# A change to a kernel

A Trainium2 kernel in raw Bass. Each change is traced through the code before it is run; then its result is given, and at the end why.

## The inputs

The reference program's inputs, by name, type and shape:

~~~text
L0_attn_x: float32 [8, 256, 256]
L0_attn_qkv_w: float32 [768, 256]
L0_attn_qkv_norm_w: float32 [256]
L0_attn_proj_w: float32 [256, 256]
L0_attn_proj_norm_w: float32 [256]
L0_attn_norm_w: float32 [256]
L0_attn_s: float32 [16]
L0_ffn_gate_w: float32 [256, 64]
L0_ffn_bias: float32 [64]
L0_ffn_w_gate: float32 [64, 256, 96]
L0_ffn_w_up: float32 [64, 256, 96]
L0_ffn_w_down: float32 [64, 96, 256]
L0_ffn_ws_gate: float32 [256, 96]
L0_ffn_ws_up: float32 [256, 96]
L0_ffn_ws_down: float32 [96, 256]
L0_c: float32 [8, 256]
L0_wmod: float32 [256, 1536]
~~~

## The kernel

This version passes the check below. Parts that the changes do not touch are left out, as marked.

~~~python
from contextlib import ExitStack
import concourse.bass as bass
from concourse import mybir
ALU = mybir.AluOpType
ACT = mybir.ActivationFunctionType
F32 = mybir.dt.float32
BF16 = mybir.dt.bfloat16
U32 = mybir.dt.uint32
AX_X = mybir.AxisListType.X
RADD = bass.bass_isa.ReduceOp.add
P = 128
B, N, C = 8, 256, 256
HEADS, HD = 16, 16
T = 128
NT = N // T
KC = C // P
HPJ = HEADS // KC
E, TOPK, F = 64, 6, 96
G, KG = 8, 4
EG = E // G
CAP = 2 * (256 * TOPK // E)
SLOTS = 64
ROWS = E * SLOTS
KEYS = C + E
TKEY = KEYS
ROWW = 324
TOKENS = B * N
SIDES = 2
YROWS = SIDES * TOKENS
FAR = 16384
PAIRS = E // 2
RING = 16
WBUF = 8
OBUF = 4
XBUF = 8
QUADS = RING // 2
NBUF = 2
EPS_F = 1.1920928955078125e-07
EPS_LN = 1e-5
EPS_O = 1e-6
ROUTE_SCALE = 2.5
MAGIC = 12582912.0
ROUTE_STEPS = 17
OUT = -1.0e30
PICK = -2.0e30
def spread(ap, at, n):
    dims = [list(d) for d in ap.ap]
    dims.insert(at, [0, n])
    return bass.AP(ap.tensor, ap.offset, dims)
def seen(eng, sem, count):
    if isinstance(count, int) and count <= 0:
        return
    eng.wait_ge(sem, count)
def adaln_attention_moe(nc, x, qkv_w, qkv_norm_w, proj_w, proj_norm_w, norm_w, s, gate_w, bias,
                        w_gate, w_up, w_down, ws_gate, ws_up, ws_down, c, wmod, out):
    with ExitStack() as ctx:
        def sb(name, shape, dt=F32):
            return ctx.enter_context(nc.sbuf_tensor(name, shape, dt))
        def sem(name):
            return ctx.enter_context(nc.semaphore(name))
        rows_dram = nc.dram_tensor("rows_dram", [ROWS, ROWW], F32, kind="Internal").ap()
        y_dram = nc.dram_tensor("y_dram", [YROWS + P, C], F32, kind="Internal").ap()
        mod_dram = nc.dram_tensor("mod_dram", [B, 4 * C], F32, kind="Internal").ap()
        ident = sb("ident", [P, P])
        upper = sb("upper", [P, P], BF16)
        ones_bf = sb("ones_bf", [P, P], BF16)
        half_exp = sb("half_exp", [P, 2, 2])
        diff = sb("diff", [P, T])
        t_left = sb("t_left", [P, 1])
        part_ix = sb("part_ix", [P, 1], U32)
        part_bit = sb("part_bit", [P, 1], U32)
        y_zeros = sb("y_zeros", [P, C])
        side_base = sb("side_base", [P, SIDES // 2])
        no_token = sb("no_token", [P, 1])
        token_key = sb("token_key", [P, B * NT])
        trow = sb("trow", [P, T])
        decay = sb("decay", [P, 4, KC, 2, T])
        s_row = sb("s_row", [P, HEADS])
        s_part = sb("s_part", [P, KC])
        neg_s = sb("neg_s", [P, HEADS])
        neg_s_part = sb("neg_s_part", [P, KC])
        lam_q = sb("lam_q", [P, KC, T])
        lam_rev = sb("lam_rev", [P, HEADS])
        even_odd = sb("even_odd", [P, 2])
        head_block = sb("head_block", [P, P])
        w_qkv = sb("w_qkv", [P, KC, 3 * C])
        w_proj = sb("w_proj", [P, KC, C])
        norm_cols = sb("norm_cols", [P, 3, KC])
        q_scale = sb("q_scale", [P, 2, KC])
        stat_w = sb("stat_w", [P, KC, 2])
        gate_sb = sb("gate_sb", [P, KC, E])
        ws_gu = sb("ws_gu", [P, KC, 2, F])
        ws_d = sb("ws_d", [F, C])
        bias_row = sb("bias_row", [P, E])
        row_base = sb("row_base", [P, E])
        mod_cols = sb("mod_cols", [P, 4, B])
        abs_sum = sb("abs_sum", [P, 2])
        abs_all = sb("abs_all", [P, 2])
        w_mean = sb("w_mean", [P, 2])
        w_inv = sb("w_inv", [P, 2])
        c_sb = sb("c_sb", [B, C])
        c_sig = sb("c_sig", [B, C])
        c_cols = sb("c_cols", [P, KC, B])
        mod_rows = sb("mod_rows", [B, 4 * C])
        xa = sb("xa", [P, NT, C])
        xres = sb("xres", [P, NT, C])
        mod_b = [sb(f"mod_b{i}", [P, 3, C]) for i in range(2)]
        gb_all = sb("gb_all", [P, B, C])
        mod_cur = [sb(f"mod_cur{i}", [P, 4]) for i in range(2)]
        bn1 = sb("bn1", [P, NT, 6])
        mv1 = sb("mv1", [P, NT, 2])
        ve1 = sb("ve1", [P, NT])
        rstd1 = sb("rstd1", [P, NT])
        z1 = sb("z1", [P, NT, C])
        hT = sb("hT", [P, KC, N])
        hsq = sb("hsq", [P, KC, N])
        rr_t = sb("rr_t", [P, NT])
        rr2 = sb("rr2", [P, NT])
        a16 = [sb(f"a16_{i}", [P, NT]) for i in range(2)]
        qT = sb("qT", [P, KC, N])
        k_eo = [sb(f"k_eo{i}", [P, KC, N]) for i in range(2)]
        v_eo = [sb(f"v_eo{i}", [P, NT, HEADS // 2, 2, HD]) for i in range(2)]
        v_full = sb("v_full", [P, C])
        k_lam = sb("k_lam", [P, C])
        q_lam = sb("q_lam", [P, KC, T])
        state = sb("state", [P, KC, P])
        scm = sb("scm", [P, 4, KC, 2, T])
        oT = sb("oT", [P, NT, KC, T])
        osq = sb("osq", [P, NT, KC, T])
        fin = sb("fin", [P, 5, NT])
        fac = sb("fac", [P, NT])
        attn = sb("attn", [P, NT, C])
        x2 = [sb(f"x2_{i}", [P, NT, C]) for i in range(2)]
        bn2 = sb("bn2", [P, NT, 6])
        mv2 = sb("mv2", [P, NT, 2])
        ve2 = sb("ve2", [P, NT])
        rstd2 = sb("rstd2", [P, NT])
        z2 = sb("z2", [P, NT, C])
        h2s = sb("h2s", [P, NT, C])
        h2row = [sb(f"h2row{i}", [P, NT, ROWW]) for i in range(2)]
        h2T = sb("h2T", [P, KC, N])
        pre = sb("pre", [P, B * NT, C])
        r_exp = sb("r_exp", [P, NT, E])
        r_den = sb("r_den", [P, NT, E])
        r_sig = sb("r_sig", [P, NT, E])
        r_sc = sb("r_sc", [P, NT, E])
        g_top = sb("g_top", [P, NT * G, 8])
        g_sum = sb("g_sum", [P, NT, 2 * G])
        g_best = sb("g_best", [P, NT, 8])
        g_rep = sb("g_rep", [P, NT, 2 * G])
        g_pick = sb("g_pick", [P, NT, G])
        g_pen = sb("g_pen", [P, NT, G])
        e_val = sb("e_val", [P, NT, E])
        e_best = sb("e_best", [P, NT, 8])
        e_rep = sb("e_rep", [P, NT, E])
        sel = sb("sel", [P, NT, E])
        sel_bf = sb("sel_bf", [P, NT, E], BF16)
        carry = sb("carry", [P, NT, E], BF16)
        w_raw = sb("w_raw", [P, NT, E])
        w_sum = sb("w_sum", [P, NT])
        w_rec = sb("w_rec", [P, NT])
        keep = sb("keep", [P, NT, E])
        row_key = sb("row_key", [P, NT, E])
        key = sb("key", [P, NT, E])
        top_key = sb("top_key", [P, NT, 8])
        slot_ix = [sb(f"slot_ix{i}", [P, NT, 8], U32) for i in range(2)]
        s_exp = sb("s_exp", [F, N])
        s_gu = sb("s_gu", [F, N])
        s_h = sb("s_h", [F, N])
        sh_g = sb("sh_g", [P, NT, C])
        egu = sb("egu", [P, QUADS, 2, 4, KC, F])
        ed = sb("ed", [F, QUADS, 4, C])
        pad = sb("pad", [P, 1])
        pool_pad = sb("pool_pad", [P, 5])
        wcol = [sb(f"wcol{i}", [P, 1]) for i in range(WBUF)]
        y_row = [sb(f"y_row{i}", [P, 1], U32) for i in range(WBUF)]
        spare = scm[:].rearrange("p r j q t -> p (r j q t)")
        row_bufs = [h[:] for h in h2row] + [spare[:, NT * ROWW * i:NT * ROWW * (i + 1)].rearrange("p (n c) -> p n c", n=NT)
                            for i in range(XBUF // 2 - 2)]
        xr = [row_bufs[i // 2][:, i % 2] for i in range(XBUF)]
        xt = [attn[:, i].rearrange("p (k r) -> p k r", k=KC) for i in range(NBUF)]
        e_exp = [z1[:, i, 0:F] for i in range(NBUF)]
        e_gu = [z2[:, i, 0:F] for i in range(NBUF)]
        e_h = [h2s[:, i, 0:F] for i in range(NBUF)]
        e_ht = [s_h[:, 0:P], s_h[:, P:N]]
        e_out = ([oT[:, i].rearrange("p j t -> p (j t)") for i in range(NT)]
                 + [osq[:, i].rearrange("p j t -> p (j t)") for i in range(OBUF - NT)])
        flat = egu[:].rearrange("p a g e k f -> p (a g e k f)")
        qkv_raw = flat[:, 0:6 * C].rearrange("p (a c) -> p a c", a=6)
        proj_raw = flat[:, 6 * C:8 * C].rearrange("p (a c) -> p a c", a=2)
        wmod_sb = flat[:, 8 * C:20 * C].rearrange("p (k n) -> p k n", k=2)
        abs_rows, sign_rows = h2s[0:B], z2[0:B]
        zeros = scm[:].rearrange("p r j q t -> p (r j q t)")[:, 0:4 * ROWW]
        y_in = [flat[:, SIDES * NT * C * b:SIDES * NT * C * (b + 1)].rearrange("p (a i c) -> p a i c", a=SIDES, c=C)
                for b in range(B)]
        ps_s = ctx.enter_context(nc.psum_tensor("ps_s", [P, 4, 512], F32))
        ps_o = ctx.enter_context(nc.psum_tensor("ps_o", [P, 512], F32))
        ps_a = ctx.enter_context(nc.psum_tensor("ps_a", [P, 512], F32))
        ps_b = ctx.enter_context(nc.psum_tensor("ps_b", [P, 512], F32))
        ps_c = ctx.enter_context(nc.psum_tensor("ps_c", [P, 512], F32))
        e_xt = [ps_a[:, 0:C], ps_b[:, 0:C]]
        e_gups = [ps_s[:, i, 0:2 * F] for i in range(NBUF)]
        e_hts = [ps_s[0:F, NBUF + i, 0:P] for i in range(NBUF)]
        e_dn = [ps_c[:, 0:C], ps_o[:, 0:C]]
        names = """
        prologue_step ln1_step ln2_step silu_step slot_step factor_step route ld_small ld_norms ld_c ld_wmod ld_qkvw
        ld_projw ld_gate ld_shared ld_xa ld_xres ld_modb0 ld_modb1 ld_gb e_free st_fill ld_xr0 ld_xr1 ld_xr2 ld_xr3 st_mod st_zero st_rows0 st_rows1 st_put0 st_put1
        st_put2 st_put3 st_out c_zero c_fill c_shape c_neg c_decay0 c_decay c_lam c_misc q_abs
        q_all q_tern q_tp q_sc q_w m_exp m_silu m_tp m_ct m_mm m_cols m_rows0 m_rows ln1_ve ln1_rstd
        z1_ready xt_done mod_cur_ready hT_ready hsq_ready q_done q_taken k_done k_taken v_done
        v_taken kt_done rr_a rr2_ready a16_ready klam_ready qlam_ready kv_done state_ready sc0 sc1
        mk0 mk1 pv0 pv1 o_taken os_done f1 f5 f_ready proj_done attn_ready x2_ready ln2_ve ln2_rstd
        z2_ready h2_mul h2_ready h2t_done h2T_ready lg_done lg_exp r1 selbf_ready w_ready
        carry_ready gu_done sg_exp sg1 sh_ready dn_done sh_gated pre_ready pos_done slots_ready xtp
        xt_taken wcol_ready gup ge_exp gh_ready htp ht_taken dnp e_evac settled put_step put_row
        y_sum y_gb y_out
        """.split() + [f"ld_quad{i}" for i in range(QUADS)] + [f"ld_y{b}" for b in range(B)]
        S = {n: sem(n) for n in names}
        block = ctx.enter_context(nc.Block())
        x_t = x.rearrange("b (i p) c -> b p i c", p=P)
        out_t = out.rearrange("b (i p) c -> b p i c", p=P)
        wg_v = w_gate.rearrange("(r e) (p k) f -> r p e k f", e=4, k=KC)
        wu_v = w_up.rearrange("(r e) (p k) f -> r p e k f", e=4, k=KC)
        wd_v = w_down.rearrange("(r e) f c -> r f e c", e=4)
        rows_v = rows_dram.rearrange("(r n p) c -> r p n c", p=P, n=2)
        fill_v = y_dram[0:YROWS].rearrange("(b p r) c -> b p (r c)", b=B, p=P).rearrange("b p (a n) -> b p a n", n=C)
        y_v = y_dram[0:YROWS].rearrange("(a b i p) c -> b p a i c", a=SIDES, b=B, p=P)
        def token_steps(eng, step):
            for s in range(3):
                step(s, s % 2, s // 2, max(s - 1, 0) // 2)
            with eng.Fori(0, (B - 4) // 2) as i:
                step(2 * i + 3, 1, i + 1, i + 1)
                step(2 * i + 4, 0, i + 2, i + 1)
            step(B - 1, 1, (B - 1) // 2, (B - 2) // 2)
            step(B, 0, B // 2, (B - 1) // 2)
            step(B + 1, 1, (B + 1) // 2, B // 2)
        def pair_steps(eng, step):
            for q in range(-1, 2):
                step(q, 0, q)
            turns = (PAIRS - 3) // RING
            with eng.Fori(0, turns) as i:
                for m in range(2, 2 + RING):
                    step(RING * i + m, i, m)
            for q in range(RING * turns + 2, PAIRS + 2):
                step(q, 0, q)
        def turn(i, m, n):
            return RING // n * i + m // n
        def before(v, start):
            return isinstance(v, int) and v < start
        def at_end(v, end):
            return isinstance(v, int) and v >= end
        @block.sync
        def _(sp):
            sp.dma_start(c_sb[:], c).then_inc(S["ld_c"], 16)
            sp.dma_start(s_row[:], spread(s, 0, P)).then_inc(S["ld_small"], 16)
            for j in range(KC):
                for a in range(HPJ):
                    sp.dma_start(s_part[HD * a:HD * a + HD, j:j + 1], spread(s[HPJ * j + a:HPJ * j + a + 1], 0, HD)
                                 ).then_inc(S["ld_small"], 16)
            sp.dma_start(xa[:], x_t[0]).then_inc(S["ld_xa"], 16)
            sp.dma_start(gate_sb[:], gate_w.rearrange("(k p) e -> p k e", p=P)).then_inc(S["ld_gate"], 16)
            sp.dma_start(ws_gu[:, :, 0], ws_gate.rearrange("(k p) f -> p k f", p=P)).then_inc(S["ld_shared"], 16)
            sp.dma_start(ws_gu[:, :, 1], ws_up.rearrange("(k p) f -> p k f", p=P)).then_inc(S["ld_shared"], 16)
            sp.dma_start(ws_d[:], ws_down).then_inc(S["ld_shared"], 16)
            sp.wait_ge(S["c_zero"], 1)
            sp.dma_start(rows_dram.rearrange("(p r) c -> p (r c)", p=P).rearrange("p (a n) -> p a n", n=4 * ROWW),
                         spread(zeros, 1, ROWS // P // 4)).then_inc(S["st_zero"], 16)
            sp.wait_ge(S["m_rows"], 1)
            sp.dma_start(mod_dram, mod_rows[:]).then_inc(S["st_mod"], 16)
            sp.wait_ge(S["st_mod"], 16)
            sp.dma_start(gb_all[:], spread(mod_dram[:, 3 * C:4 * C], 0, P)).then_inc(S["ld_gb"], 16)
            sp.wait_ge(S["q_tp"], 1)
            sp.wait_ge(S["m_mm"], 1)
            def load_quad(r, slot):
                sp.dma_start(egu[:, slot, 0], wg_v[r]).then_inc(S[f"ld_quad{slot}"], 16)
                sp.dma_start(egu[:, slot, 1], wu_v[r]).then_inc(S[f"ld_quad{slot}"], 16)
                sp.dma_start(ed[:, slot], wd_v[r]).then_inc(S[f"ld_quad{slot}"], 16)
            def step(s, par, h, hp):
                if at_end(s, B):
                    return
                if not at_end(s, B - 1):
                    sp.wait_ge(S["z1_ready"], s + 1)
                    sp.dma_start(xa[:], x_t[s + 1]).then_inc(S["ld_xa"], 16)
                seen(sp, S["h2_ready"], s - 1)
                sp.dma_start(mod_b[par][:].rearrange("p a c -> p (a c)"),
                             spread(mod_dram[s, 0:3 * C], 0, P)).then_inc(S[f"ld_modb{par}"], 16)
                if before(s, 3):
                    for r in range(QUADS * s // 3, QUADS * (s + 1) // 3):
                        load_quad(r, r)
                seen(sp, S["x2_ready"], s)
                sp.dma_start(xres[:], x_t[s]).then_inc(S["ld_xres"], 16)
            token_steps(sp, step)
            for par in range(2):
                sp.wait_ge(S[f"st_rows{par}"], 16 * B // 2 * NT * TOPK)
            def load_rows(d, buf):
                sp.dma_start(row_bufs[buf], rows_v[d]).then_inc(S[f"ld_xr{buf}"], 16)
            for d in range(XBUF // 2):
                load_rows(d, d)
            for d in range(XBUF // 2, PAIRS // 2):
                first = 2 * d - XBUF
                sp.wait_ge(S["xtp"], first + 2)
                sp.wait_ge(S["put_row"], first + 2)
                load_rows(d, d % (XBUF // 2))
                if first // 2 + QUADS < PAIRS // 2:
                    sp.wait_ge(S["dnp"], first + 2)
                    load_quad(first // 2 + QUADS, first // 2 % QUADS)
            for n in range(OBUF):
                sp.wait_ge(S[f"st_put{n}"], 16 * PAIRS // OBUF)
            for b in range(0, B, 2):
                for a in range(SIDES):
                    sp.dma_start(y_in[b][:, a], y_v[b][:, a]).then_inc(S[f"ld_y{b}"], 16)
            for b in range(B):
                sp.wait_ge(S["y_out"], b + 1)
                sp.dma_start(out_t[b], y_in[b][:, 0]).then_inc(S["st_out"], 16)
            sp.wait_ge(S["st_out"], 16 * B)
        @block.gpsimd
        def _(pool):
            g = nc.gpsimd
            last_row = g.to_reg(ROWS - 1)
            g.memset(zeros, 0.0).then_inc(S["c_zero"], 1)
            g.memset(ident[:], 0.0)
            g.memset(upper[:], 1.0)
            g.memset(head_block[:], 1.0)
            g.memset(half_exp[:, 0], -0.5)
            g.memset(half_exp[:, 1], 0.5)
            g.memset(y_zeros[:], 0.0)
            for i in range(2):
                g.memset(v_eo[i][:], 0.0)
            g.memset(carry[:], 0.0)
            g.memset(stat_w[:], 1.0)
            g.iota(part_ix[:], pattern=[[0, 1]], base=0, channel_multiplier=1)
            g.iota(t_left[:], pattern=[[0, 1]], base=T, channel_multiplier=-1, allow_small_or_imprecise_dtypes=True)
            g.iota(trow[:], pattern=[[1, T]], base=0, channel_multiplier=0, allow_small_or_imprecise_dtypes=True)
            g.iota(no_token[:], pattern=[[0, 1]], base=YROWS, channel_multiplier=1,
                   allow_small_or_imprecise_dtypes=True)
            g.iota(token_key[:], pattern=[[P, B * NT]], base=-FAR, channel_multiplier=1,
                   allow_small_or_imprecise_dtypes=True)
            for i in range(2):
                g.memset(h2row[i][:, :, TKEY + 1:ROWW], 0.0)
            g.iota(row_base[:], pattern=[[-SLOTS, E]], base=ROWS, channel_multiplier=0,
# ... lines 341 to 356 left out
            pool.wait_ge(S["c_decay0"], 1)
            dv = decay[:].rearrange("p r j q t -> p (r j q) t")
            g.affine_select(out=dv, in_=dv, pattern=[[0, HEADS], [1, T]], compare_op=ALU.is_ge, fill=0.0,
                            base=0, channel_multiplier=-1).then_inc(S["c_decay"], 1)
            def power(out_, in_, which, ready, done, n):
                pool.wait_ge(S[ready], n)
                g.tensor_tensor(out_, in_, half_exp[:, which], ALU.pow).then_inc(S[done], 1)
            def settle(at):
                return g.tensor_tensor(pool_pad[:, at:at + 1], half_exp[:, 0, 0:1], half_exp[:, 0, 0:1], ALU.add)
            def dispatch(b, par, tile):
                if tile == 0:
                    pool.wait_ge(S["slots_ready"], b + 1)
                    pool.wait_ge(S["w_ready"], b + 1)
                    pool.wait_ge(S["h2_ready"], b + 1)
                    settle(par)
                for j in range(TOPK):
                    g.indirect_dma_start(
                        out=rows_dram, out_offset=bass.IndirectOffsetOnAxis(ap=slot_ix[par][:, tile, j:j + 1], axis=0),
                        in_=h2row[par][:, tile, :], in_offset=None, bounds_check=last_row,
                        oob_is_err=False).then_inc(S[f"st_rows{par}"], 16)
# ... lines 377 to 405 left out
            def put(q):
# ... lines 407 to 410 left out
                settle(2).then_inc(S["put_step"], 1)
                before_it = q - SIDES // 2
                if before_it >= 0:
                    pool.wait_ge(S[f"st_put{before_it % OBUF}"], 16 * (before_it // OBUF + 1))
# ... lines 415 to 421 left out
        def _(act):
# ... lines 423 to 430 left out
            def copy(out_, in_, scale=1.0):
                return a.activation(out_, in_, ACT.Copy, scale=scale)
# ... lines 433 to 435 left out
            for h in range(HEADS):
                last = a.activation(decay[:, h % 8 // 2, h // 8, h % 2], diff[:], ACT.Exp, scale=neg_s[:, h:h + 1])
            last.then_inc(S["c_decay0"], 1)
            for j in range(KC):
# ... lines 440 to 454 left out
            def step(s, par, h, hp):
                has_prev = not before(s, 1) and not at_end(s, B + 1)
                cur = not at_end(s, B)
                if cur:
                    a.dma_start(fill_v[s], spread(y_zeros[:], 1, N * SIDES // P)).then_inc(S["st_fill"], 16)
                if cur:
                    act.wait_ge(S["q_done"], s + 1)
# ... lines 462 to 498 left out
            def load_y():
                for n in range(OBUF):
                    act.wait_ge(S[f"st_put{n}"], 16 * PAIRS // OBUF)
                for b in range(1, B, 2):
                    for i in range(SIDES):
                        a.dma_start(y_in[b][:, i], y_v[b][:, i]).then_inc(S[f"ld_y{b}"], 16)
            def pair_step(q, i, m):
                if not before(q, 0) and not at_end(q, PAIRS):
# ... lines 507 to 522 left out
        def _(dve):
            v = nc.vector
            def settle():
                v.memset(pad[:], 0.0)
            def norm_stats(b, x_, bn, mv, ve, pre_):
                for i in range(NT):
                    last = v.bn_stats(bn[:, i], x_[:, i])
                last.then_inc(S[pre_ + "_step"], 1)
                dve.wait_ge(S[pre_ + "_step"], 2 * b + 1)
                settle()
                for i in range(NT):
                    last = v.bn_aggr(mv[:, i], bn[:, i])
                last.then_inc(S[pre_ + "_step"], 1)
                dve.wait_ge(S[pre_ + "_step"], 2 * b + 2)
                v.tensor_scalar(ve[:], mv[:, :, 1], EPS_LN, None, ALU.add).then_inc(S[pre_ + "_ve"], 1)
            def norm_apply(b, x_, mv, rstd, z, pre_, z_sem):
                dve.wait_ge(S[pre_ + "_rstd"], b + 1)
                for i in range(NT):
                    last = v.tensor_scalar(z[:, i], x_[:, i], mv[:, i, 0:1], rstd[:, i:i + 1], ALU.subtract, ALU.mult)
                last.then_inc(S[z_sem], 1)
            def norm1_stats(b):
                dve.wait_ge(S["ld_xa"], 16 * (b + 1))
                norm_stats(b, xa, bn1, mv1, ve1, "ln1")
            def norm1_apply(b, par):
                seen(dve, S["xt_done"], b)
                norm_apply(b, xa, mv1, rstd1, z1, "ln1", "z1_ready")
                seen(dve, S["hsq_ready"], b - 1)
                v.tensor_copy(mod_cur[par][:], mod_cols[:, :, b]).then_inc(S["mod_cur_ready"], 1)
# ... lines 551 to 569 left out
            v.memset(ones_bf[:], 1.0)
            for i in range(SIDES // 2):
                for half in range(2):
                    v.memset(side_base[SLOTS * half:SLOTS * half + SLOTS, i:i + 1], float(FAR + (2 * i + half) * TOKENS))
# ... lines 574 to 593 left out
            dve.wait_ge(S["prologue_step"], 7)
            v.tensor_scalar(qkv_raw, qkv_raw, MAGIC, 1.0, ALU.subtract, ALU.min)
            v.tensor_scalar(proj_raw, proj_raw, MAGIC, 1.0, ALU.subtract, ALU.min).then_inc(S["prologue_step"], 1)
            dve.wait_ge(S["prologue_step"], 8)
            v.tensor_scalar(qkv_raw, qkv_raw, -1.0, None, ALU.max)
# ... lines 599 to 640 left out
            def state_block(b):
                dve.wait_ge(S["kv_done"], b + 1)
                seen(dve, S["pv1"], b)
                v.tensor_tensor(state[:], ps_b[:, 0:KC * P].rearrange("p (j m) -> p j m", j=KC),
                                spread(head_block[:], 1, KC), ALU.mult).then_inc(S["state_ready"], 1)
            def out_norms(b, par):
                dve.wait_ge(S["os_done"], b + 1)
                dve.wait_ge(S["a16_ready"], b + 1)
                v.scalar_tensor_tensor(out=fin[:, 1], in0=ps_o[:, 0:NT], scalar=1.0 / C, in1=a16[par][:],
                                       op0=ALU.mult, op1=ALU.mult).then_inc(S["f1"], 1)
                dve.wait_ge(S["f1"], b + 1)
                v.tensor_scalar(fin[:, 2], fin[:, 1], EPS_F * EPS_O, None, ALU.add).then_inc(S["factor_step"], 1)
                dve.wait_ge(S["factor_step"], 2 * b + 1)
                v.reciprocal(fin[:, 3], fin[:, 2]).then_inc(S["factor_step"], 1)
                dve.wait_ge(S["factor_step"], 2 * b + 2)
                v.tensor_tensor(fin[:, 4], fin[:, 3], a16[par][:], ALU.mult).then_inc(S["f5"], 1)
# ... lines 657 to 669 left out
            def mask(b, tile):
                dve.wait_ge(S[f"sc{tile}"], b + 1)
                if tile == 0:
                    seen(dve, S["pv1"], b)
                else:
                    dve.wait_ge(S["pv0"], b + 1)
                v.tensor_tensor(scm[:].rearrange("p r j q t -> p (r j q t)"), ps_s[:].rearrange("p r n -> p (r n)"),
                                decay[:].rearrange("p r j q t -> p (r j q t)"), ALU.mult).then_inc(S[f"mk{tile}"], 1)
            def router_scores(b):
                dve.wait_ge(S["lg_exp"], b + 1)
# ... lines 680 to 699 left out
                dve.wait_ge(S["route"], ROUTE_STEPS * b + 5)
                v.memset(g_best[:, :, KG:8], OUT).then_inc(S["route"], 1)
                dve.wait_ge(S["route"], ROUTE_STEPS * b + 6)
                settle()
                for i in range(NT):
                    last = v.match_replace(g_rep[:, i], g_best[:, i], g_sum[:, i], PICK)
                last.then_inc(S["route"], 1)
                dve.wait_ge(S["route"], ROUTE_STEPS * b + 7)
                v.tensor_scalar(g_pick[:], g_rep[:, :, 0:G], 1.5 * OUT, None, ALU.is_lt).then_inc(S["route"], 1)
                dve.wait_ge(S["route"], ROUTE_STEPS * b + 8)
                v.tensor_scalar(g_pen[:], g_pick[:], -OUT, OUT, ALU.mult, ALU.add).then_inc(S["route"], 1)
                dve.wait_ge(S["route"], ROUTE_STEPS * b + 9)
                r4 = r_sc[:].rearrange("p i (g e) -> p i g e", g=G)
                v.tensor_tensor(e_val[:].rearrange("p i (g e) -> p i g e", g=G), r4, spread(g_pen[:], 3, EG),
                                ALU.add).then_inc(S["route"], 1)
                dve.wait_ge(S["route"], ROUTE_STEPS * b + 10)
                settle()
                for i in range(NT):
                    last = v.max(e_best[:, i], e_val[:, i])
                last.then_inc(S["route"], 1)
                dve.wait_ge(S["route"], ROUTE_STEPS * b + 11)
                v.memset(e_best[:, :, TOPK:8], OUT).then_inc(S["route"], 1)
                dve.wait_ge(S["route"], ROUTE_STEPS * b + 12)
                settle()
                for i in range(NT):
                    last = v.match_replace(e_rep[:, i], e_best[:, i], e_val[:, i], PICK)
                last.then_inc(S["route"], 1)
                dve.wait_ge(S["route"], ROUTE_STEPS * b + 13)
                v.scalar_tensor_tensor(out=sel[:].rearrange("p i (g e) -> p i g e", g=G),
                                       in0=e_rep[:].rearrange("p i (g e) -> p i g e", g=G), scalar=1.5 * OUT,
                                       in1=spread(g_pick[:], 3, EG), op0=ALU.is_lt, op1=ALU.mult
                                       ).then_inc(S["route"], 1)
                dve.wait_ge(S["route"], ROUTE_STEPS * b + 14)
                seen(dve, S["pos_done"], b)
                v.tensor_copy(sel_bf[:], sel[:]).then_inc(S["selbf_ready"], 1)
                v.tensor_tensor(w_raw[:], sel[:], r_sig[:], ALU.mult).then_inc(S["route"], 1)
                dve.wait_ge(S["selbf_ready"], b + 1)
                v.tensor_tensor(carry[:, 1], carry[:, 0], sel_bf[:, 0], ALU.add).then_inc(S["carry_ready"], 1)
                dve.wait_ge(S["route"], ROUTE_STEPS * b + 15)
                v.tensor_reduce(w_sum[:], w_raw[:], AX_X, ALU.add).then_inc(S["route"], 1)
                dve.wait_ge(S["route"], ROUTE_STEPS * b + 16)
                v.reciprocal(w_rec[:], w_sum[:]).then_inc(S["route"], 1)
                dve.wait_ge(S["route"], ROUTE_STEPS * b + 17)
                dve.wait_ge(S["h2_ready"], b + 1)
                for i in range(NT):
                    last = v.tensor_scalar(h2row[par][:, i, C:KEYS], w_raw[:, i], w_rec[:, i:i + 1], ROUTE_SCALE,
                                           ALU.mult, ALU.mult)
                last.then_inc(S["w_ready"], 1)
            def shared(b):
                dve.wait_ge(S["sg_exp"], b + 1)
                v.scalar_tensor_tensor(out=s_gu[:], in0=s_exp[:], scalar=1.0, in1=ps_c[0:F, 0:N], op0=ALU.add,
                                       op1=ALU.mult).then_inc(S["sg1"], 1)
                dve.wait_ge(S["sg1"], b + 1)
                v.scalar_tensor_tensor(out=s_h[:], in0=s_gu[:], scalar=0.5, in1=ps_c[0:F, N:2 * N], op0=ALU.mult,
                                       op1=ALU.mult).then_inc(S["sh_ready"], 1)
            def shared_out(b, par):
                dve.wait_ge(S["dn_done"], b + 1)
                dve.wait_ge(S["ld_gb"], 16)
                v.tensor_tensor(sh_g[:], ps_b[:].rearrange("p (i c) -> p i c", i=NT), spread(gb_all[:, b], 1, NT),
                                ALU.mult).then_inc(S["sh_gated"], 1)
                dve.wait_ge(S["sh_gated"], b + 1)
                v.tensor_tensor(pre[:, bass.ds(NT * b, NT)], sh_g[:], x2[par][:], ALU.add).then_inc(S["pre_ready"], 1)
            def slots(b, par):
                dve.wait_ge(S["pos_done"], b + 1)
                pos = ps_c[:, 0:NT * E].rearrange("p (i e) -> p i e", i=NT)
                v.scalar_tensor_tensor(out=keep[:], in0=pos, scalar=float(CAP), in1=sel[:], op0=ALU.is_lt,
                                       op1=ALU.mult)
                v.tensor_tensor(row_key[:], spread(row_base[:], 1, NT), pos, ALU.subtract).then_inc(S["slot_step"], 1)
                v.tensor_tensor(carry[:, 0], carry[:, 1], sel_bf[:, 1], ALU.add)
                dve.wait_ge(S["slot_step"], 3 * b + 1)
                v.tensor_tensor(key[:], keep[:], row_key[:], ALU.mult).then_inc(S["slot_step"], 1)
                dve.wait_ge(S["slot_step"], 3 * b + 2)
                settle()
                for i in range(NT):
                    last = v.max(top_key[:, i], key[:, i])
                last.then_inc(S["slot_step"], 1)
                dve.wait_ge(S["slot_step"], 3 * b + 3)
                v.tensor_copy(h2row[par][:, :, TKEY], token_key[:, bass.ds(NT * b, NT)])
                v.tensor_scalar(slot_ix[par][:], top_key[:], -1.0, float(ROWS), ALU.mult,
                                ALU.add).then_inc(S["slots_ready"], 1)
            def step(s, par, h, hp):
                cur, nxt = not at_end(s, B), not at_end(s, B - 1)
                has_prev = not before(s, 1) and not at_end(s, B + 1)
                has_two = not before(s, 2)
                if has_two:
                    router_scores(s - 2)
                if nxt:
                    norm1_stats(s + 1)
                if has_two:
                    shared(s - 2)
                if has_prev:
                    out_norms(s - 1, 1 - par)
                if cur:
                    rms(s, par)
                if has_two:
                    router_choice(s - 2, par)
                if cur:
                    mask(s, 0)
                if cur:
                    state_block(s)
                if has_prev:
                    residual(s - 1, 1 - par, hp)
                if nxt:
                    norm1_apply(s + 1, 1 - par)
                if has_prev:
                    seen(dve, S["h2_mul"], s - 1)
                    norm_apply(s - 1, x2[1 - par], mv2, rstd2, z2, "ln2", "z2_ready")
                if cur:
                    mask(s, 1)
                if has_two:
                    slots(s - 2, par)
                    shared_out(s - 2, par)
            dve.wait_ge(S["c_lam"], 1)
            dve.wait_ge(S["c_shape"], 2)
            dve.wait_ge(S["c_decay"], 1)
            dve.wait_ge(S["st_zero"], 16)
            token_steps(dve, step)
            def pair_step(q, i, m):
                if not at_end(q, PAIRS - 1):
                    n = (m + 1) % NBUF
                    dve.wait_ge(S["xtp"], q + 2)
                    seen(dve, S["gup"], q)
                    v.tensor_copy(xt[n].rearrange("p k r -> p (k r)"), e_xt[n]).then_inc(S["xt_taken"], 1)
                if not before(q, 0) and not at_end(q, PAIRS):
                    n = m % NBUF
                    dve.wait_ge(S["ge_exp"], q + 1)
                    v.scalar_tensor_tensor(out=e_gu[n], in0=e_exp[n], scalar=1.0, in1=e_gups[n][:, 0:F],
                                           op0=ALU.add, op1=ALU.mult).then_inc(S["silu_step"], 1)
                    dve.wait_ge(S["silu_step"], q + 1)
                    v.scalar_tensor_tensor(out=e_h[n], in0=e_gu[n], scalar=0.5, in1=e_gups[n][:, F:2 * F],
                                           op0=ALU.mult, op1=ALU.mult).then_inc(S["gh_ready"], 1)
                if not at_end(q, PAIRS - 1):
                    x, w = (m + 1) % XBUF, (m + 1) % WBUF
                    dve.wait_ge(S["e_free"], q + 2)
                    for half in range(2):
                        rows = slice(SLOTS * half, SLOTS * half + SLOTS)
                        e = 2 * q + (2 + half)
                        last = v.tensor_copy(wcol[w][rows], xr[x][rows, bass.ds(C + e, 1)])
                    last.then_inc(S["wcol_ready"], 1)
                    side = (m + 1) % (SIDES // 2)
                    v.tensor_scalar(y_row[w][:], xr[x][:, TKEY:TKEY + 1], side_base[:, side:side + 1], no_token[:, 0:1],
                                    ALU.add, ALU.min).then_inc(S["put_row"], 1)
            pair_steps(dve, pair_step)
            for b in range(B):
                dve.wait_ge(S[f"ld_y{b}"], 16 * SIDES)
                v.tensor_tensor(y_in[b][:, 0], y_in[b][:, 0], y_in[b][:, 1], ALU.add).then_inc(S["y_sum"], 1)
                dve.wait_ge(S["y_sum"], b + 1)
                v.tensor_tensor(y_in[b][:, 0], y_in[b][:, 0], spread(gb_all[:, b], 1, NT), ALU.mult).then_inc(S["y_gb"], 1)
                dve.wait_ge(S["y_gb"], b + 1)
                v.tensor_tensor(y_in[b][:, 0], y_in[b][:, 0], pre[:, NT * b:NT * b + NT], ALU.add).then_inc(S["y_out"], 1)
        @block.tensor
        def _(pe):
            mm = nc.tensor
            pe.wait_ge(S["m_silu"], 1)
            pe.wait_ge(S["c_shape"], 2)
            for k in range(KC):
                last = mm.transpose(ps_o[:, B * k:B * k + B], c_sb[:, P * k:P * k + P], ident[0:B, 0:B])
            last.then_inc(S["m_tp"], 1)
            pe.wait_ge(S["m_ct"], 1)
            pe.wait_ge(S["ld_wmod"], 16)
            for i in range(4):
                for k in range(KC):
                    mm.matmul(ps_o[:, 64 + B * i:64 + B * i + B], wmod_sb[:, k, P * i:P * i + P], c_cols[:, k],
                             start=(k == 0), stop=(k == KC - 1))
            for i, ps in enumerate((ps_b, ps_c)):
                for k in range(KC):
                    last = mm.matmul(ps[0:B, :], c_cols[:, k], wmod_sb[:, k, 512 * (i + 1):512 * (i + 2)],
                                    start=(k == 0), stop=(k == KC - 1))
            last.then_inc(S["m_mm"], 1)
            def norm1_transpose(b):
                pe.wait_ge(S["z1_ready"], b + 1)
                seen(pe, S["h2T_ready"], b - 1)
                seen(pe, S["rr_a"], b)
                seen(pe, S["klam_ready"], b)
                for j in range(KC):
                    for i in range(NT):
                        last = mm.transpose(ps_a[:, N * j + T * i:N * j + T * i + T], z1[:, i, P * j:P * j + P], ident[:])
                last.then_inc(S["xt_done"], 1)
            pe.wait_ge(S["q_tern"], 1)
            for k in range(KC):
                for o in range(4):
                    mm.transpose(ps_s[:, k, P * o:P * o + P], qkv_raw[:, o, P * k:P * k + P], ident[:])
                for o in range(2):
                    mm.transpose(ps_s[:, 2, C * k + P * o:C * k + P * o + P], qkv_raw[:, 4 + o, P * k:P * k + P], ident[:])
                for o in range(2):
                    last = mm.transpose(ps_s[:, 3, C * k + P * o:C * k + P * o + P], proj_raw[:, o, P * k:P * k + P], ident[:])
            last.then_inc(S["q_tp"], 1)
            norm1_transpose(0)
            pe.wait_ge(S["q_w"], 1)
            pe.wait_ge(S["m_rows0"], 1)
            pe.wait_ge(S["m_cols"], 1)
            pe.wait_ge(S["c_misc"], 1)
            pe.wait_ge(S["ld_gate"], 16)
            pe.wait_ge(S["ld_shared"], 48)
            def project_qkv(b):
                pe.wait_ge(S["hT_ready"], b + 1)
                pe.wait_ge(S["hsq_ready"], b + 1)
                for j in range(KC):
                    for k in range(KC):
                        last = mm.matmul(ps_a[:, N * j:N * j + N], w_qkv[:, k, P * j:P * j + P], hT[:, k],
                                        start=(k == 0), stop=(k == KC - 1))
                last.then_inc(S["q_done"], 1)
                seen(pe, S["lg_exp"], b - 1)
                seen(pe, S["state_ready"], b)
                for j in range(KC):
                    for k in range(KC):
                        last = mm.matmul(ps_b[:, N * j:N * j + N], w_qkv[:, k, C + P * j:C + P * j + P], hT[:, k],
                                        start=(k == 0), stop=(k == KC - 1))
                last.then_inc(S["k_done"], 1)
                pe.wait_ge(S["q_taken"], b + 1)
                for i in range(NT):
                    for k in range(KC):
                        last = mm.matmul(ps_a[:, C + i:C + i + 1], hsq[:, k, T * i:T * i + T], stat_w[:, 0, 0:1],
                                        start=(k == 0), stop=(k == KC - 1))
                for k in range(KC):
                    last = mm.matmul(ps_a[:, 0:C], hT[:, k, 0:T], w_qkv[:, k, C:2 * C], start=(k == 0), stop=(k == KC - 1))
                last.then_inc(S["kt_done"], 1)
                seen(pe, S["sh_ready"], b - 1)
                seen(pe, S["v_taken"], b)
                for i in range(NT):
                    for k in range(KC):
                        last = mm.matmul(ps_c[:, C * i:C * i + C], hT[:, k, T * i:T * i + T], w_qkv[:, k, 2 * C:3 * C],
                                        start=(k == 0), stop=(k == KC - 1))
                last.then_inc(S["v_done"], 1)
            def first_state(b):
                pe.wait_ge(S["klam_ready"], b + 1)
                pe.wait_ge(S["v_taken"], b + 1)
                pe.wait_ge(S["k_taken"], b + 1)
                for j in range(KC):
                    last = mm.matmul(ps_b[:, P * j:P * j + P], k_lam[:, P * j:P * j + P], v_full[:, P * j:P * j + P],
                                    start=True, stop=True)
                last.then_inc(S["kv_done"], 1)
            def out_stats(b):
                pe.wait_ge(S["o_taken"], b + 1)
                for i in range(NT):
                    for k in range(KC):
                        last = mm.matmul(ps_o[:, i:i + 1], osq[:, i, k], stat_w[:, k, 1:2],
                                        start=(k == 0), stop=(k == KC - 1))
                last.then_inc(S["os_done"], 1)
            def project_out(b):
                seen(pe, S["sh_ready"], b)
                seen(pe, S["v_taken"], min(b + 2, B) if isinstance(b, int) else b + 2)
                for i in range(NT):
                    for k in range(KC):
                        last = mm.matmul(ps_c[:, C * i:C * i + C], oT[:, i, k], w_proj[:, k],
                                        start=(k == 0), stop=(k == KC - 1))
                last.then_inc(S["proj_done"], 1)
            def scores(b, tile):
                if tile == 0:
                    pe.wait_ge(S["k_taken"], b + 1)
                    pe.wait_ge(S["q_taken"], b + 1)
                    seen(pe, S["mk1"], b)
                else:
                    pe.wait_ge(S["mk0"], b + 1)
                ts = slice(T * tile, T * tile + T)
                for j in range(KC):
                    for q in range(2):
                        col = T * (2 * j + q)
                        for r in range(4):
                            last = mm.matmul(ps_s[:, r, col:col + T], k_eo[q][32 * r:32 * r + 32, j, ts],
                                             qT[32 * r:32 * r + 32, j, ts], start=True, stop=True)
                last.then_inc(S[f"sc{tile}"], 1)
            def values(b, tile):
                if tile == 0:
                    seen(pe, S["f1"], b)
                    pe.wait_ge(S["v_taken"], b + 1)
                else:
                    pe.wait_ge(S["state_ready"], b + 1)
                    pe.wait_ge(S["qlam_ready"], b + 1)
                pe.wait_ge(S[f"mk{tile}"], b + 1)
                for j in range(KC):
                    dst = ps_o[:, 256 * tile + T * j:256 * tile + T * j + T]
                    if tile:
                        mm.matmul(dst, state[:, j], q_lam[:, j], start=True, stop=False, skip_group_check=True)
                    for q in range(2):
                        for r in range(4):
                            vq = v_eo[q][:, tile, 4 * j + r].rearrange("p q d -> p (q d)")
                            last = mm.matmul(dst[32 * r:32 * r + 32], vq, scm[:, r, j, q],
                                             start=(q == 0 and not tile), stop=(q == 1), skip_group_check=True)
                last.then_inc(S[f"pv{tile}"], 1)
            def norm2_transpose(b, par):
                pe.wait_ge(S["h2_ready"], b + 1)
                for j in range(KC):
                    for i in range(NT):
                        last = mm.transpose(ps_a[:, N * j + T * i:N * j + T * i + T], h2row[par][:, i, P * j:P * j + P],
                                           ident[:])
                last.then_inc(S["h2t_done"], 1)
            def logits(b):
                pe.wait_ge(S["h2T_ready"], b + 1)
                seen(pe, S["state_ready"], min(b + 2, B) if isinstance(b, int) else b + 2)
                seen(pe, S["sh_gated"], b)
                for i in range(NT):
                    for k in range(KC):
                        last = mm.matmul(ps_b[:, E * i:E * i + E], h2T[:, k, T * i:T * i + T], gate_sb[:, k],
                                        start=(k == 0), stop=(k == KC - 1))
                last.then_inc(S["lg_done"], 1)
            def gate_up(b):
                pe.wait_ge(S["attn_ready"], b + 1)
                seen(pe, S["slots_ready"], b)
                for g_ in range(2):
                    for k in range(KC):
                        last = mm.matmul(ps_c[0:F, N * g_:N * g_ + N], ws_gu[:, k, g_], h2T[:, k],
                                        start=(k == 0), stop=(k == KC - 1))
                last.then_inc(S["gu_done"], 1)
            def shared_down(b):
                pe.wait_ge(S["sh_ready"], b + 1)
                pe.wait_ge(S["lg_exp"], b + 1)
                seen(pe, S["state_ready"], min(b + 3, B) if isinstance(b, int) else b + 3)
                for i in range(NT):
                    last = mm.matmul(ps_b[:, C * i:C * i + C], s_h[:, T * i:T * i + T], ws_d[:], start=True, stop=True)
                last.then_inc(S["dn_done"], 1)
            def positions(b):
                seen(pe, S["attn_ready"], min(b + 2, B) if isinstance(b, int) else b + 2)
                pe.wait_ge(S["selbf_ready"], b + 1)
                pe.wait_ge(S["carry_ready"], b + 1)
                for i in range(NT):
                    mm.matmul(ps_c[:, E * i:E * i + E], upper[:], sel_bf[:, i], start=True, stop=False)
                    last = mm.matmul(ps_c[:, E * i:E * i + E], ones_bf[:], carry[:, i], start=False, stop=True)
                last.then_inc(S["pos_done"], 1)
# ... lines 1019 to 1083 left out
_INS = ["L0_attn_x", "L0_attn_qkv_w", "L0_attn_qkv_norm_w", "L0_attn_proj_w", "L0_attn_proj_norm_w",
        "L0_attn_norm_w", "L0_attn_s", "L0_ffn_gate_w", "L0_ffn_bias", "L0_ffn_w_gate", "L0_ffn_w_up",
        "L0_ffn_w_down", "L0_ffn_ws_gate", "L0_ffn_ws_up", "L0_ffn_ws_down", "L0_c", "L0_wmod"]
def kernel(**inputs):
# ... lines 1088 to 1092 left out
    for name in _INS:
        a = np.ascontiguousarray(inputs[name])
        arrays[f"in_{name}"] = a
        args.append(nc.dram_tensor(f"in_{name}", a.shape, mybir.dt.from_np(a.dtype), kind="ExternalInput").ap())
    args.append(nc.dram_tensor("out", (B, N, C), F32, kind="ExternalOutput").ap())
# ... lines 1098 to 1101 left out
~~~

## The check

Each version is built for the chip and then run in the instruction-level simulator with its race detector on. The run must end, and the outputs must be finite and agree with the reference within bounds. A version can fail by a data race, a semaphore race, a deadlock, NaN or inf, wrong values, a read of memory that it has not written, or a refusal by the build. The simulator fills memory that was never written with NaN and refuses most reads of bytes that still belong to an earlier tile. The race detector takes semaphore waits and drains, with what follows from them, as order. Queue order serves between TensorE's matmuls and transposes, except in the row-tile case below; on another engine it does not order a compute instruction's write after an earlier compute instruction's read, whatever the distance. It also counts as data races, when nothing orders them, two engines on one PSUM bank and 32-partition quadrant, reads included; two matmuls from different row tiles of one tiling mode into one bank and quadrant; and two Pool instructions in which different Q7 cores both read or both write the same 16 partitions, the cores being counted from each operand's start partition. A wait on an engine's compute instruction covers its earlier compute instructions. Most reads of SBUF or PSUM bytes last written under another tensor's name are refused, padding included.

## Change 1, to the kernel above

~~~diff
--- before.py
+++ after.py
@@ -25,7 +25,7 @@
 TKEY = KEYS
 ROWW = 324
 TOKENS = B * N
-SIDES = 2
+SIDES = 4
 YROWS = SIDES * TOKENS
 FAR = 16384
 PAIRS = E // 2
@@ -192,7 +192,9 @@
         abs_rows, sign_rows = h2s[0:B], z2[0:B]
         zeros = scm[:].rearrange("p r j q t -> p (r j q t)")[:, 0:4 * ROWW]
         y_in = [flat[:, SIDES * NT * C * b:SIDES * NT * C * (b + 1)].rearrange("p (a i c) -> p a i c", a=SIDES, c=C)
-                for b in range(B)]
+                for b in range(min(B, 24 // SIDES))]
+        y_in += [big.rearrange("p (a i c) -> p a i c", a=SIDES, c=C)
+                 for big in (spare, decay[:].rearrange("p r j q t -> p (r j q t)"))]
         ps_s = ctx.enter_context(nc.psum_tensor("ps_s", [P, 4, 512], F32))
         ps_o = ctx.enter_context(nc.psum_tensor("ps_o", [P, 512], F32))
         ps_a = ctx.enter_context(nc.psum_tensor("ps_a", [P, 512], F32))
@@ -842,8 +844,10 @@
             pair_steps(dve, pair_step)
             for b in range(B):
                 dve.wait_ge(S[f"ld_y{b}"], 16 * SIDES)
+                v.tensor_tensor(y_in[b][:, 0:2], y_in[b][:, 0:2], y_in[b][:, 2:4], ALU.add).then_inc(S["y_sum"], 1)
+                dve.wait_ge(S["y_sum"], 2 * b + 1)
                 v.tensor_tensor(y_in[b][:, 0], y_in[b][:, 0], y_in[b][:, 1], ALU.add).then_inc(S["y_sum"], 1)
-                dve.wait_ge(S["y_sum"], b + 1)
+                dve.wait_ge(S["y_sum"], 2 * b + 2)
                 v.tensor_tensor(y_in[b][:, 0], y_in[b][:, 0], spread(gb_all[:, b], 1, NT), ALU.mult).then_inc(S["y_gb"], 1)
                 dve.wait_ge(S["y_gb"], b + 1)
                 v.tensor_tensor(y_in[b][:, 0], y_in[b][:, 0], pre[:, NT * b:NT * b + NT], ALU.add).then_inc(S["y_out"], 1)
~~~

### Trace

1. Hunks in order.
   - `SIDES` goes from 2 to 4. This reaches `YROWS`, `y_dram`, `side_base`, `no_token`, `fill_v`, `y_v`, `before_it`, `side`, `load_y`, the SP reload loop and the `ld_y` wait.
   - `y_in` becomes `24 // SIDES` = 6 views of `egu`, plus all of `scm` (through `spare`) and all of `decay`.
   - The DVE tail gains one add of `y_in[b][:, 2:4]` into `y_in[b][:, 0:2]`. The `y_sum` waits become 2b+1 and 2b+2.

2. Shapes. TOKENS = 2048, so YROWS = 8192. `fill_v` splits 8192 rows into 8 × 128 × 8, a 2048-wide row cut into 8 × 256. Its source spread is N*SIDES//P = 8, so they match. `y_v` needs 4·8·2·128 = 8192. `fill_v[s]` for s = 0..7 covers every side row, still with eight increments of `st_fill`.

3. View sizes. `egu` holds 8·2·4·2·96 = 12288 words per partition. One `y_in` takes 4·2·256 = 2048, so six end exactly at 12288. `scm` and `decay` are each 4·2·2·128 = 2048. The list has 8 entries and nothing overlaps. `side_base` grows by 4 bytes per partition.

4. Row indices. `side_base[:, i]` holds 16384 + (2i+half)·2048. A real key is token − 16384, so y_row = token + side·2048, at most 2047 + 6144 = 8191. An empty row has key 0, which gives at least 16384 and is clamped to 8192+p. FAR still exceeds 8319, and all values are exact in fp32. `v.memset(side_base...)` fills both columns, i = 0 and 1.

5. Which side a pair gets: `side = (m + 1) % (SIDES // 2)` for pair q+1. In the loop q = 16i+m, and outside it m = q, so parity agrees. Even pairs use sides 0,1 and odd pairs use 2,3. Within a pair the two halves use different sides.

6. Put order. `before_it = q - SIDES // 2` is now q−2. Put 2 waits `st_put0` ≥ 16, put 3 waits `st_put1` ≥ 16, put 17 waits `st_put3` ≥ 64 and put 31 waits `st_put1` ≥ 128. Accumulates onto a shared side stay ordered. If put q increments `st_put{q%4}`, as the final counts imply, puts q and q−4 are chained through q−2, so two puts never have increments in flight on one semaphore.

7. Do neighbouring puts share bytes? Their side rows are disjoint. Empty slots (at least 16 per expert, CAP being 48) are sent to 8192+p, the same row in puts q and q+1, which may now overlap. Whether those rows are written or dropped by a bounds check sits in the omitted part of `put`. The values there are never read, since `y_v` stops at YROWS. `dispatch` keeps several indirect writes to `rows_dram` in flight, so an indirect write does not claim its whole target. This remains a risk, without a printed line deciding it.

8. Is `y_row`/`wcol`/`e_out` reuse still safe? The rings are 8 and 4 deep, both even. A wait on put q−4 reaches q−8 through the q−2 chain, or directly on the same semaphore. The maker of `e_free` is left out.

9. Reuse of `egu` slots 6 and 7. The last quad, r = 15, goes to slot 7 and serves pairs 30 and 31. SP and `load_y` wait all four `st_put{n}` ≥ 128, so put 31 has landed, and its down matmul comes before it. TensorE starts and completes matmuls in order, so earlier reads are covered.

10. Reuse of `scm`. `row_bufs[2]` and `[3]` fill words 0..1295, read by PE transposes and by DVE for `wcol` and `y_row`. Pair 31's `put_row` and result precede its put. SP loads b = 6 after the `st_put` waits, so those reads are finished.

11. Reuse of `decay`. Its last printed read is `mask(7, 1)`, ahead of the whole pair phase on DVE. ACT loads b = 7 after the puts, which descend from later DVE work. All 2048 words are written by four DMAs before DVE reads them under the same tensor.

12. Counts. Each b gets four DMAs (SP even, ACT odd), and `ld_y` ≥ 64 is the full total. `y_sum`: b = 0 waits 1, 2; b = 3 waits 7, 8; b = 7 waits 15, 16, with two increments per trip. The first add yields sides 0+2 and 1+3, and the second sums them. Each dependent read has a wait, which the Trainium skill requires on VectorE.

13. Legality. The new operand has shape [128, 2, 2, 256], contiguous in SBUF, no deeper than the `e_val` operands. In and out coincide exactly.

14. Weighing. Sizes, indices, counts and reuse all close. The riskiest new access is the overlap of puts q and q−1; for real rows it closes on `side = (m + 1) % (SIDES // 2)`. The shared discard rows stay the main doubt. The forecast is a pass.

Verdict before the run: it passes the check (chance of passing: 71 in 100).

### Result

The version failed with a data race.

~~~text
RaceCondition: Single-core race (core 0)
READ(y_dram) without proper synchronization with prior op WRITE(y_dram) that updates st_put0 to 16, but this READ only waited on st_put0 >= 0. Both are SDMA packets (numbered per (queue, engine) ring, over the whole run, in the order their producers registered them): prior is packet #96 on SWDGE queue 0 (qPoolDynamic) engine 4; current is packet #97 on SWDGE queue 0 (qPoolDynamic) engine 4: same ring (engine 4), but no packet from #96 up to (not including) #97 carries DMB, and a bit on the later packet itself orders nothing before it. Remedy: DMB on the earlier packet (or one between them) if  [cut]
Prior Instruction I-546 :  PL DMACopy out=[dt.float32@y_dram_set:[[256, 8320], [1, 256]]] in=[dt.float32@oT_set:[[512, 128], [1, 256]], dt.uint32@y_row0_set:[[1, 128], [1, 1]], R[Pool_val_8319_540]] queue=qPoolDynamic mode=Copy oob_is_err=True cce_op=AluOpType.add single_packet=False ant_dge_precooked=False  update:S[st_put0]+=16
Current Instruction I-551 :  PL DMACopy out=[dt.float32@y_dram_set:[[256, 8320], [1, 256]]] in=[dt.float32@oT_set+256:[[512, 128], [1, 256]], dt.uint32@y_row1_set:[[1, 128], [1, 1]], R[Pool_val_8319_540]] queue=qPoolDynamic mode=Copy oob_is_err=True cce_op=AluOpType.add single_packet=False ant_dge_precooked=False  update:S[st_put1]+=16
~~~

## Trying a fix

Step 7 named it: the discard row shared by puts 0 (`st_put0`) and 1 (`st_put1`). `Pool_val_8319` bounds above 8192+p, so those rows are accumulated, and `before_it = q - SIDES // 2` no longer orders neighbours. The message is cut. A repair can use zeroed discard rows per `side`.

~~~diff
--- before.py
+++ after.py
@@ -27,5 +27,5 @@
 TOKENS = B * N
 SIDES = 4
-YROWS = SIDES * TOKENS
+YROWS = SIDES * TOKENS + B * P
 FAR = 16384
 PAIRS = E // 2
@@ -72,5 +72,5 @@
         y_zeros = sb("y_zeros", [P, C])
         side_base = sb("side_base", [P, SIDES // 2])
-        no_token = sb("no_token", [P, 1])
+        no_token = sb("no_token", [P, SIDES // 2])
         token_key = sb("token_key", [P, B * NT])
         trow = sb("trow", [P, T])
@@ -227,5 +227,5 @@
         rows_v = rows_dram.rearrange("(r n p) c -> r p n c", p=P, n=2)
         fill_v = y_dram[0:YROWS].rearrange("(b p r) c -> b p (r c)", b=B, p=P).rearrange("b p (a n) -> b p a n", n=C)
-        y_v = y_dram[0:YROWS].rearrange("(a b i p) c -> b p a i c", a=SIDES, b=B, p=P)
+        y_v = y_dram[0:SIDES * TOKENS].rearrange("(a b i p) c -> b p a i c", a=SIDES, b=B, p=P)
         def token_steps(eng, step):
             for s in range(3):
@@ -334,5 +334,5 @@
             g.iota(t_left[:], pattern=[[0, 1]], base=T, channel_multiplier=-1, allow_small_or_imprecise_dtypes=True)
             g.iota(trow[:], pattern=[[1, T]], base=0, channel_multiplier=0, allow_small_or_imprecise_dtypes=True)
-            g.iota(no_token[:], pattern=[[0, 1]], base=YROWS, channel_multiplier=1,
+            g.iota(no_token[:], pattern=[[-P, SIDES // 2]], base=YROWS - P, channel_multiplier=1,
                    allow_small_or_imprecise_dtypes=True)
             g.iota(token_key[:], pattern=[[P, B * NT]], base=-FAR, channel_multiplier=1,
@@ -459,5 +459,5 @@
                 cur = not at_end(s, B)
                 if cur:
-                    a.dma_start(fill_v[s], spread(y_zeros[:], 1, N * SIDES // P)).then_inc(S["st_fill"], 16)
+                    a.dma_start(fill_v[s], spread(y_zeros[:], 1, YROWS // (B * P))).then_inc(S["st_fill"], 16)
                 if cur:
                     act.wait_ge(S["q_done"], s + 1)
@@ -840,5 +840,5 @@
                     last.then_inc(S["wcol_ready"], 1)
                     side = (m + 1) % (SIDES // 2)
-                    v.tensor_scalar(y_row[w][:], xr[x][:, TKEY:TKEY + 1], side_base[:, side:side + 1], no_token[:, 0:1],
+                    v.tensor_scalar(y_row[w][:], xr[x][:, TKEY:TKEY + 1], side_base[:, side:side + 1], no_token[:, side:side + 1],
                                     ALU.add, ALU.min).then_inc(S["put_row"], 1)
             pair_steps(dve, pair_step)
~~~

Even puts now discard at 9088+p and odd puts at 8960+p, so neighbours share no row; puts of one parity keep the `before_it` wait. YROWS = 9216 splits into 8 × 128 × 9, so the eight fills also zero both ranges with unchanged counts. The left-out bound likely follows YROWS or the tensor shape, as its value 8319 suggests. A bound written otherwise, or a left-out reuse of `y_row` or `e_out` that relied on neighbouring puts being ordered, is the remaining risk. Chance of passing: 77 in 100.

The patched version passed the check.

The pass confirms that separate discard rows are enough, so the checker compares rows and not the whole tensor range. The left-out bound was guessed, and the pass agrees. The cause's "bounds above 8192+p" is wrong at p = 127, where both are 8319; that row is still within the bound. The need for "zeroed" rows was not tested alone. The patch cures the fault and keeps the overlap, at the price of 1024 more rows; it was not run on a chip.

## Why change 1 failed

What decides the case is the rule of the Trainium skill's DMA page: nothing holds the bytes between an accumulate's read and its write, so a second one needs the first one's semaphore. With two sides, `before_it` was q−1 and supplied that wait for discard rows too.

On a chip, additions could be lost, but only in discard rows, and `y_dram[0:YROWS]` in `y_v` never reads those. By the code the output would be unharmed (not run).

The trace in hindsight. Step 7 reached the place and let it go. It noted "the same row in puts q and q+1, which may now overlap", then leaned on "The values there are never read" and on `dispatch`. The first is false as written: the accumulate of the next put reads those values, and that is the READ(y_dram) of the message. Only the output is free of them, and the check counts unordered accesses whether or not the output uses the bytes. The second is right that an indirect write does not claim its whole target, but it says nothing of two puts that name one row. `dispatch` also differs: it sends plain copies, which do not read their target, and its empty entries get index `ROWS`, past `last_row`, while a put accumulates into its discard rows.

Step 7 also left open a drop by the bounds check, though `y_dram` is allocated with `YROWS + P` rows and `no_token` has `base=YROWS`, which pointed to rows meant to be written. Step 14 then closed the overlap on `side = (m + 1) % (SIDES // 2)` for real rows only, and let the discard rows pass as a doubt.

Step 6's arithmetic holds, but it proved order only for puts of one parity. Putting q = 1 into `before_it` would have shown no wait at all. The patched version leaves that arithmetic alone and makes `no_token` depend on `side`, as the real rows already did.

To carry over. When a change lets accumulating indirect DMAs overlap by giving them separate destination regions, check the padding or discard rows too: if both can name one, the pair is an unordered read-modify-write, even if the output never uses the result.
